# A change to a kernel

A Trainium2 kernel in raw Bass. Each change is traced through the code before it is run; then its result is given, and at the end why.

## The inputs

The reference program's inputs, by name, type and shape:

~~~text
x: float32 [2, 1024, 256]
ctx_768: float32 [2, 77, 192]
L0_attn_Wq: float32 [256, 256]
L0_attn_Wk: float32 [256, 256]
L0_attn_Wv: float32 [256, 256]
L0_attn_Wo: float32 [256, 256]
L0_attn_last_k_init: float32 [63, 16, 16]
L0_attn_last_v_init: float32 [63, 16, 16]
L0_xattn_w_q: float32 [256, 1024]
L0_xattn_w_k: float32 [192, 1024]
L0_xattn_w_v: float32 [192, 1024]
L0_xattn_w_out: float32 [1024, 256]
L0_xattn_b_out: float32 [256]
L0_ffn_shared_w1: float32 [256, 1024]
L0_ffn_shared_b1: float32 [1024]
L0_ffn_shared_w2: float32 [1024, 256]
L0_ffn_shared_b2: float32 [256]
L0_ffn_router_w: float32 [256, 8]
L0_ffn_router_b: float32 [8]
L0_ffn_exp_w1: float32 [8, 256, 1024]
L0_ffn_exp_b1: float32 [8, 1024]
L0_ffn_exp_w2: float32 [8, 1024, 256]
L0_ffn_exp_b2: float32 [8, 256]
~~~

## The kernel

This version passes the check below. Parts that the changes do not touch are left out, as marked.

~~~python
import numpy as np
import concourse.bass as bass
from concourse import mybir
from concourse.alu_op_type import AluOpType as ALU
ACT = mybir.ActivationFunctionType
AX = mybir.AxisListType
F32 = mybir.dt.float32
F32R = mybir.dt.float32r
BF16 = mybir.dt.bfloat16
I32 = mybir.dt.int32
U32 = mybir.dt.uint32
P = 128
# ... lines 13 to 15 left out
class Region:
    def __init__(self, nc, start, end):
        self.nc, self.at, self.end = nc, start, end
    def place(self, name, shape, dtype):
        size = int(np.prod(shape[1:])) * (2 if dtype == BF16 else 4)
        t = self.nc.alloc_sbuf_tensor_at(name, shape, dtype, offset=self.at)
        self.at += (size + 63) // 64 * 64
        assert self.at <= self.end, (name, self.at, self.end)
# ... lines 24 to 37 left out
def decoder_layer(nc, x, ctx, wq, wk, wv, wo, last_k, last_v, xq, xk, xv, xo, xb,
                  sw1, sb1, sw2, sb2, rw, rb, ew1, eb1, ew2, eb2, out):
    B, L, D = x.shape
    TOK = B * L
    NT = TOK // P
    TB = L // P
    W1, H, DH = last_k.shape
    W = W1 + 1
    DC = D // P
    CK, CD = ctx.shape[1:]
# ... lines 48 to 55 left out
    E, _, FF = ew1.shape
    KF = FF // P
    BLOCKS = (2 * TOK) // P + 2 * E
    HG = 4
    PAIRS = H // 2
    PR = 2 * DH
    SPAN = 2 * P
    HB = P // 2
# ... lines 64 to 70 stand in the diff
    top = nc.sbuf_usable_end
    keep = Region(nc, base, base + 24 * 1024)
    X = keep.place("X", [P, NT, D], F32)
    ident = keep.place("ident", [P, P], F32)
    identb = keep.place("identb", [P, P], BF16)
    ones = keep.place("ones", [P, P], BF16)
    before = keep.place("before", [P, P], BF16)
# ... lines 78 to 81 left out
    shared_b1 = keep.place("shared_b1", [P, KF], F32)
# ... lines 83 to 85 left out
    r1 = keep.at
# ... lines 87 to 91 left out
    WN = 2 * KF * D
    GT = 2
    GN = GT * P
    GROUPS = NT // GT
# ... lines 96 to 108 left out
    WTh = reg.place("WTh", [P, DC, 4 * D], F32R)
    WTl = reg.place("WTl", [P, DC, 4 * D], F32R)
    kinit = reg.place("kinit", [3 * PR, PAIRS, W], F32R)
# ... lines 112 to 114 left out
    flat = [reg.place(f"flat_{n}", [P, 2, DC, SPAN], F32R) for n in "qk"]
    xn = [reg.place(f"xn{i}", [P, D], F32) for i in range(2)]
    xth = reg.place("xth", [P, DC, SPAN], F32R)
    xtl = reg.place("xtl", [P, DC, SPAN], F32R)
    stats = reg.place("stats", [P, 16], F32)
    idle = Region(nc, r1 + 4 * WN, r2)
    Q = [idle.place(f"Q{i}", [3 * PR, PAIRS, 2, 2, HB], F32R) for i in range(2)]
# ... lines 122 to 128 left out
    V1 = reg.place("V1", [P, 4, D], F32)
# ... lines 130 to 192 left out
    hth = reg.place("hth", [P, KF, GN], F32R)
    reg = Region(nc, r3p, top)
    htl = reg.place("htl", [P, KF, GN], F32R)
# ... lines 196 to 206 left out
    PQ = [nc.alloc_psum_tensor(f"PQ{i}", [P, 2, 512], F32) for i in range(4)]
# ... lines 208 to 214 left out
    def split_product(pe, o, left, right, start, stop):
        (lh, ll), (rh, rl) = left, right
        pe.matmul(o, lh, rh, start=start, stop=False)
        pe.matmul(o, lh, rl, start=False, stop=False)
        return pe.matmul(o, ll, rh, start=False, stop=stop)
# ... lines 220 to 235 left out
    q_out, k_out = sem("q_out"), sem("k_out")
    q_in, k_in = [sem(f"q_in{u}") for u in range(2)], [sem(f"k_in{u}") for u in range(2)]
    c_names = ("ln", "xn", "xT", "xh", "xl", "S", "max", "exp", "rd", "nrm", "pT", "ph", "pl", "o",
# ... lines 239 to 246 left out
    f_names = ("xT", "xh", "xl", "up", "add", "act", "hT", "hh", "hl", "dn", "y")
    f = {n: sem("f_" + n) for n in f_names}
    f_x, f_st = sem("f_x"), sem("f_st")
    h_names = ("xT", "xh", "xl", "up", "act", "hh", "hl", "dn", "y")
# ... lines 251 to 255 left out
    C = CREDIT
# ... lines 257 to 263 left out
    def chunks_gone_from(bank):
        return max(m + 1 for m in range(CHUNKS) if BANK_OF[m] == bank)
# ... lines 266 to 270 left out
    def _(sp):
# ... lines 272 to 275 left out
        sp.dma_start(xk_sb[:, :, :], xk.rearrange("(c p) n -> p c n", p=CH)).then_inc(ld["xk"], 16)
        sp.dma_start(xv_sb[:, :, :], xv.rearrange("(c p) n -> p c n", p=CH)).then_inc(ld["xv"], 16)
# ... lines 278 to 290 stand in the diff
            else:
                sp.wait_ge(a["S"], C + 4 * (t - 1))
# ... lines 293 to 302 stand in the diff
            if t:
                sp.wait_ge(a["S"], C + 4 * (t - 1) + 2)
            else:
# ... lines 306 to 316 stand in the diff
                     sw1.rearrange("(c p) f -> p c f", p=P)).then_inc(ld_raw, 16)
        sp.dma_start(raw[:, DC * FF:].rearrange("p (c n) -> p c n", c=KF),
# ... lines 319 to 326 stand in the diff
            keys_in(2 * p + 1)
        slot_tiles = slots.rearrange("(t p) d -> t p d", p=P)
# ... lines 329 to 345 left out
        def load_block(i):
            at = place_of(i)
            sp.dma_start(xf_sb[:, :], slot_tiles[bass.ds(at, 1)].rearrange("t p d -> p (t d)")).then_inc(f_x, 16)
        def store_block(i):
            at = place_of(i)
            sp.dma_start(slot_tiles[bass.ds(at, 1)].rearrange("t p d -> p (t d)"), y_sb[:, :]).then_inc(f_st, 16)
# ... lines 352 to 373 left out
    def is_tile(t):
        return 0 <= t < NT
    @block.gpsimd
    def _(pool):
        pool.memset(ident[:, :], 0.0).then_inc(ident_made, 1)
# ... lines 379 to 427 left out
        for t in range(4):
            inverse_deviation(stats, a["ln"], t)
            if t == 1:
                pool.wait_ge(a["ln"], C + 8)
                pool.wait_ge(p_pe, CH_VW)
                pool.memset(Q[0][:, :, :, :, :].bitcast(F32), 0.0).then_inc(made, 1)
# ... lines 434 to 440 left out
        def first_values(t):
# ... lines 442 to 447 left out
            pool.tensor_copy(V0[u][own, :], V1[0:HB, t % 4, :]).then_inc(a["v0"], 1)
            pool.wait_ge(a["v0"], C + t + 1)
            pass_waits(pool)
            pool.tensor_copy(V0[u][prev, :], vinit[HB:P, :] if t % TB == 0 else V1[HB:P, (t - 1) % 4, :]).then_inc(a["vp"], 1)
# ... lines 452 to 482 left out
        def split_half(place, half, highs, done):
# ... lines 484 to 487 left out
            pool.tensor_tensor(low, raw[:, cols], high.bitcast(F32), ALU.subtract).then_inc(done, 1)
# ... lines 489 to 497 left out
        def cross(i, par, on):
# ... lines 499 to 502 left out
            if on[1]:
                t = i - 1
                part = bass.ds(t * (WN // NT), WN // NT)
                high, low = wts[:, 0, 0, part], wts[:, 0, 1, part]
                pool.tensor_copy(high, raw[:, part]).then_inc(c["wh"], 1)
                pool.wait_ge(c["wh"], C + t + 1)
                pool.tensor_tensor(low, raw[:, part], high.bitcast(F32), ALU.subtract).then_inc(c["wl"], 1)
# ... lines 510 to 560 left out
        for t in range(NT):
            if t and t % BURST == 0:
                pool.wait_ge(h["up"], 4 * (FRONT + t // BURST) + 1)
# ... lines 564 to 570 stand in the diff
    def self_m(t):
        return PQ[3][:, t % 2, 0:D]
    BANKS = ((PQ[0][:, 0, :], 0, 6), (PQ[0][:, 1, :], 6, 12), (PQ[1][:, 0, :], 12, XH))
    cross_x = PQ[1][:, 1, 0:D]
    cross_t = (PQ[2][:, 0, :], PQ[2][:, 1, :], PQ[3][:, 0, :])
    TCH = ((0, 4), (4, 8), (8, FC))
    cross_o = PQ[3][:, 1, 0:D]
    cross_l = PQ[3][:, 1, 512 - E:512]
    cross_x3 = PQ[1][:, 1, D:2 * D]
    up = PQ[0]
    down_t = PQ[1]
    down_y = PQ[2][:, 0, 0:D]
    ffn_x = PQ[2][:, 1, 0:D]
    pair_banks = (PQ[0][:, 0, :], PQ[0][:, 1, :], PQ[1][:, 0, :], PQ[1][:, 1, :])
    tile_banks = (PQ[2][:, 0, 0:D], PQ[3][:, 0, 0:D])
    group_x = PQ[2][:, 1, :]
    def up_banks(g):
        return pair_banks if g else (*pair_banks[:3], PQ[3][:, 0, :])
    def turned_bank(g):
        return group_x if g else PQ[1][:, 0, :]
# ... lines 591 to 593 left out
    def _(pe):
        def begins(n):
# ... lines 596 to 598 left out
            return PQ[BANK_OF[n]]
        pe.wait_ge(ident_made, 2)
        pe.wait_ge(ld["w4"], 64)
        for ch in range(DC):
            ps = begins(CH_WT + ch)
            for n in range(4):
                for r in range(DC):
                    last = pe.transpose(ps[:, n // 2, n % 2 * D + r * P:n % 2 * D + (r + 1) * P],
                                        w4[:, n, r, ch * P:(ch + 1) * P], ident[:, :])
# ... lines 608 to 615 left out
        for ch in range(2):
# ... lines 617 to 625 left out
        for p in range(H // 2):
            last = pe.transpose(ps[0:3 * PR, p // 4, p % 4 * W:(p % 4 + 1) * W],
                                kst[:, p, :, :].rearrange("p c k -> p (c k)"), ident[0:W, 0:W])
# ... lines 629 to 631 left out
        for first, w_sb, s in ((CH_K, xk_sb, "xk"), (CH_V, xv_sb, "xv")):
            pe.wait_ge(ld[s], 16)
            for ch in range(2):
                ps = begins(first + ch)
                for p in range(4):
                    o = ps[:, p // 2, p % 2 * B * CK:(p % 2 + 1) * B * CK]
                    at = (4 * ch + p) * P
                    for half in range(2):
                        last = pe.matmul(o, w_sb[:, half, at:at + P], cT[:, half, :], start=half == 0, stop=half == 1)
# ... lines 641 to 654 left out
        def value_products(n):
            b, c0 = VW_CH[n]
            ps = begins(CH_VW + n)
            for ch in range(c0, min(c0 + 4, FC)):
                M = vw_rows(ch)
                o = ps[0:M, (ch - c0) // 2, (ch - c0) % 2 * D:((ch - c0) % 2 + 1) * D]
                over = [p for p in range(HP) if 2 * CK * p < ch * P + M and 2 * CK * (p + 1) > ch * P]
                for p in over:
                    at = P + ch * P - 2 * CK * p
                    values, place = values_of(p)
                    last = pe.matmul(o, values[:, place, b, at:at + M], xo_sb[:, p, :],
                                     start=p == over[0], stop=p == over[-1])
# ... lines 667 to 701 stand in the diff
            t, s = n // 4, n % 4
            q, second, g = t % 2, s // 2, s % 2
            if s == 0:
                pe.wait_ge(q_in[q], 192 * (t // 2 + 1))
                pe.wait_ge(k_in[q], 48 * (t // 2 + 1))
                if t % TB == 0:
                    pe.wait_ge(a_k0, t // TB + 1)
            if n == 0:
                pe.wait_ge(p_act, CH_VW + 4)
                pe.wait_ge(p_dve, CH_VW + 4)
            pe.wait_ge(a["exp"], C + n - 1)
            ps = self_s[:, s % 2, :]
            turn = 1 if second or q else 0
            pe.matmul(ps, identb[:, :], window[:, turn, :, :, :].rearrange("p j e n -> p (j e n)"), start=True, stop=False)
            for j in range(4):
                p = 4 * g + j
                if second:
# ... lines 719 to 721 left out
                last = pe.matmul(ps[:, j * P:(j + 1) * P], Q[q][:, p, second, :, :].rearrange("p e n -> p (e n)"), blocks,
                                 start=False, stop=j == 3)
            last.then_inc(a["S"], 1)
        def transposed(n):
# ... lines 726 to 731 left out
            for j in range(4):
                last = pe.transpose(self_t[:, s % 2, j * P:(j + 1) * P], prob[s][:, j, :], ident[:, :])
            last.then_inc(a["tr"], 1)
        def output(n):
# ... lines 736 to 743 left out
            at = (s % 2 * 2 + s // 2) * P
            for j in range(4):
                p = 4 * (s % 2) + j
                left = V1[:, t % 4, 32 * p:32 * p + 32] if s >= 2 else V0[t % 2][:, 32 * p:32 * p + 32]
                last = pe.matmul(self_o(t)[32 * j:32 * j + 32, at:at + P], left, pt[s % 2][:, j, :], start=True, stop=True)
            last.then_inc(a["pv"], 1)
        def projected_out(t):
            pe.wait_ge(a["ol"], C + t + 1)
            for g in range(DC):
                last = split_product(pe, self_m(t), [m[:, g, :, :].rearrange("p b n -> p (b n)") for m in (oth, otl)],
                                     (WTh[:, g, 3 * D:4 * D], WTl[:, g, 3 * D:4 * D]), g == 0, g == 1)
            last.then_inc(a["op"], 1)
        def self_attention(i):
            t, p = i - 1, (i + 1) // 2
            odd = i % 2 == 1
            begins_pair = p < NT // 2
            has_values = not odd and i < NT
            for s in range(4):
# ... lines 762 to 764 left out
                if 0 <= n - 3 < 4 * NT:
                    output(n - 3)
                if 0 <= n - 2 < 4 * NT:
# ... lines 768 to 776 stand in the diff
                    projected_out(t - 2)
                if has_values and s == 2:
                    values(i // 2, 1)
                    if i // 2 + 1 < NT // 2:
                        inputs_turned(i // 2 + 1)
        pe.wait_ge(p_act, CH_VW)
# ... lines 783 to 791 stand in the diff
        value_products(3)
        inputs_turned(1)
        value_products(4)
        value_products(5)
        sweep_self_attention(self_attention)
        pe.wait_ge(a["x1"], C + NT)
        def cross(i, par, on):
            if on[2]:
                batch = bass.ds((i - 2) // TB, 1)
                pe.wait_ge(c["xh"], C + i - 1)
                pe.wait_ge(c["xl"], C + i - 1)
                for k, (ps, h0, h1) in enumerate(BANKS):
                    pe.wait_ge(c["exp"], C + (i - 3) * 3 + k + 1)
                    for ch in range(DC):
                        right = [m[:, batch, ch, h0 * CK:h1 * CK].rearrange("p b n -> p (b n)") for m in (Ah, Al)]
                        last = split_product(pe, ps[:, 0:(h1 - h0) * CK], (xt2h[:, ch, :], xt2l[:, ch, :]),
                                             right, ch == 0, ch == 1)
                    last.then_inc(c["S"], 1)
            if on[1]:
                pe.wait_ge(c["xn"], C + i)
                pe.wait_ge(c["xl"], C + i - 1)
                pe.wait_ge(c["x3"], C + i - 5)
                for ch in range(DC):
                    last = pe.transpose(cross_x[:, ch * P:(ch + 1) * P], xn2[:, ch * P:(ch + 1) * P], ident[:, :])
                last.then_inc(c["xT"], 1)
            if on[4]:
# ... lines 818 to 821 left out
                for k, (c0, c1) in enumerate(TCH):
                    pe.wait_ge(c["pl"], C + (i - 4) * 3 + k + 1)
                    for n in range(c0, c1):
                        M = vw_rows(n)
                        right = [m[0:M, batch, n, :].rearrange("p b d -> p (b d)") for m in (VWh, VWl)]
                        last = split_product(pe, cross_o, (pth[0:M, n, :], ptl[0:M, n, :]), right, n == 0, n == FC - 1)
                last.then_inc(c["o"], 1)
            if on[5]:
                pe.wait_ge(c["xn3"], C + i - 4)
                if on[1]:
                    pe.wait_ge(c["xl"], C + i)
# ... lines 833 to 836 left out
            if on[3]:
                pe.wait_ge(c["nrm"], C + i - 2)
                flat = prob2[1 - par][:, :, :].rearrange("p h k -> p (h k)")
                for k, (c0, c1) in enumerate(TCH):
                    pe.wait_ge(c["pl"], C + (i - 4) * 3 + k + 1)
                    for n in range(c0, c1):
                        M = vw_rows(n)
                        last = pe.transpose(cross_t[k][0:M, (n - c0) * P:(n - c0 + 1) * P], flat[:, n * P:n * P + M], ident[:, :])
# ... lines 845 to 861 left out
        def group_transposes(g):
# ... lines 863 to 866 left out
            pe.wait_ge(c["x3c"], C + GT * (g + 1))
            pe.wait_ge(h["xl"], g)
            for m in range(GT):
                for ch in range(DC):
                    last = pe.transpose(turned_bank(g)[:, ch * GN + m * P:ch * GN + (m + 1) * P],
                                        XN3[:, GT * g + m, ch * P:(ch + 1) * P], ident[:, :])
            last.then_inc(h["xT"], 1)
        def group_up(g, pairs=range(4)):
            pe.wait_ge(h["xl"], g + 1)
            for pair in pairs:
                bank = up_banks(g)[pair]
                for k in range(2):
                    for ch in range(DC):
                        at = ch * FF + (2 * pair + k) * P
                        left = [wts[:, 0, part, at:at + P] for part in range(2)]
                        o = bank[:, k * GN:(k + 1) * GN]
                        pe.matmul(o, left[0], gxh[:, ch, :], start=ch == 0, stop=False)
                        pe.matmul(o, left[0], gxl[:, ch, :], start=False, stop=False)
# ... lines 885 to 901 stand in the diff
        def second_up():
            pe.wait_ge(c["pl"], C + 3 * NT)
# ... lines 904 to 911 left out
        def routed_up(e):
            place = 1 + e % 2
            for n in range(2):
                for ch in range(DC):
                    at = ch * FF + n * 512
                    last = split_product(pe, up[:, n, :], (fxh[:, ch, :], fxl[:, ch, :]),
                                         [wts[:, place, part, at:at + 512] for part in range(2)], ch == 0, ch == 1)
                last.then_inc(f["up"], 1)
        def routed_transposes(i):
            pe.wait_ge(f_x, i * 16 + 16)
            for ch in range(DC):
                last = pe.transpose(ffn_x[:, ch * P:(ch + 1) * P], xf_sb[:, ch * P:(ch + 1) * P], ident[:, :])
            last.then_inc(f["xT"], 1)
        def routed_down(e, i):
            place = 1 + e % 2
            pe.wait_ge(f["hl"], C + i * 2 + 2)
            pe.wait_ge(f["y"], C + i)
            for k in range(KF):
                at = DC * FF + k * D
                last = split_product(pe, down_y, (hth[:, k, 0:P], htl[:, k, 0:P]),
                                     [wts[:, place, part, at:at + D] for part in range(2)], k == 0, k == KF - 1)
            last.then_inc(f["dn"], 1)
        def routed_turns(i):
            for n in range(2):
                pe.wait_ge(f["act"], C + i * 2 + n + 1)
                for k in range(4):
                    last = pe.transpose(down_t[:, n, k * P:(k + 1) * P], hact[:, (4 * n + k) * P:(4 * n + k + 1) * P], ident[:, :])
# ... lines 939 to 945 left out
        pe.wait_ge(h["y"], GT * FRONT)
        routed_transposes(0)
        begin = 0
        for e in range(E):
            end = pe.value_load(ends[0:1, e:e + 1], min_val=2 * (e + 1), max_val=BLOCKS)
            pe.wait_ge(w1_split, e + 1)
            pe.wait_ge(f["xl"], C + begin + 1)
# ... lines 953 to 958 left out
            with pe.Fori(begin + 1, end) as i:
                pe.wait_ge(f["xl"], C + i + 1)
# ... lines 961 to 964 left out
            begin = end
        routed_down(E - 1, begin - 1)
        pe.wait_ge(f["y"], C + begin)
# ... lines 968 to 973 left out
    def _(act):
        def copy(o, i, scale=1.0):
            return nc.scalar.activation(o, i, ACT.Copy, scale=scale)
# ... lines 977 to 984 left out
        copy(kst[:, :, 0, :].bitcast(F32R), lastk[:, :, :].rearrange("w (a e) d -> w a (e d)", e=2)).then_inc(ks_hi, 1)
        for ch in range(DC):
            act.wait_ge(p_pe, CH_WT + ch + 1)
            copy(WTh[:, ch, :], PQ[BANK_OF[CH_WT + ch]][:, :, :].rearrange("p a n -> p (a n)")).then_inc(p_act, 1)
        act.wait_ge(p_pe, CH_CT + 1)
        copy(cT[:, 0, :], PQ[BANK_OF[CH_CT]][0:CH, 0, 0:B * CK]).then_inc(p_act, 1)
        for ch in range(2):
            act.wait_ge(p_pe, CH_WQ + ch + 1)
            copy(wqT[:, 4 * ch:4 * ch + 2, :], PQ[BANK_OF[CH_WQ + ch]][:, 0, :].rearrange("p (a d) -> p a d", a=2)).then_inc(p_act, 1)
        act.wait_ge(p_pe, CH_KI + 1)
        copy(kinit[:, 0:4, :], PQ[BANK_OF[CH_KI]][0:3 * PR, 0, 0:4 * W].rearrange("p (a w) -> p a w", a=4)).then_inc(p_act, 1)
        act.wait_ge(kv_made, 3)
        for first in (CH_K, CH_V):
            for ch in range(2):
                act.wait_ge(p_pe, first + ch + 1)
                for q in range(2):
                    for r in range(2):
                        half = slice(r * XD, (r + 1) * XD)
                        src = PQ[BANK_OF[first + ch]][half, 0, q * B * CK:(q + 1) * B * CK].rearrange("p (b k) -> p b k", b=B)
                        p = 4 * ch + q
                        if first == CH_K:
                            last = copy(KB[half, :, p, r * CK:(r + 1) * CK], src, XD ** -0.5)
                        else:
                            values, place = values_of(p)
                            last = copy(values[half, place, :, P + r * CK:P + (r + 1) * CK], src)
                last.then_inc(p_act, 1)
        for n in range(8):
            b, ch, half = n // 4, n // 2 % 2, n % 2
            act.wait_ge(p_pe, CH_A + n + 1)
            copy(Ah[:, b, ch, half * HALF:(half + 1) * HALF].rearrange("p (a n) -> p a n", a=2),
                 PQ[BANK_OF[CH_A + n]][:, :, 0:HALF // 2]).then_inc(p_act, 1)
        def values_high(n):
            b, c0 = VW_CH[n]
            act.wait_ge(p_pe, CH_VW + n + 1)
            ps = PQ[BANK_OF[CH_VW + n]]
            if c0 == 0:
                act.wait_ge(vw_biased, b + 1)
            if c0 + 4 <= FC:
                last = copy(VWh[:, b, c0:c0 + 4, :].rearrange("p (a c) d -> p a (c d)", a=2), ps[:, :, :])
            else:
                copy(VWh[:, b, c0, :], ps[:, 0, 0:D])
                last = copy(VWh[0:FLAST, b, c0 + 1, :], ps[0:FLAST, 0, D:2 * D])
            last.then_inc(p_act, 1)
# ... lines 1028 to 1044 stand in the diff
            act.wait_ge(a["tr"], C + n - 3)
            for j in range(4):
                u = 4 * s + j
# ... lines 1048 to 1050 left out
        def evicted(n):
            act.wait_ge(a["tr"], C + n + 1)
            act.wait_ge(a["pv"], C + n - 1)
            copy(pt[1][:, :, :].rearrange("p j n -> p (j n)"), self_t[:, 1, :]).then_inc(a["ev1"], 1)
# ... lines 1055 to 1057 left out
            nc.scalar.activation(of0[:, :, :, :].rearrange("p g b n -> p (g b) n"), self_o(t).rearrange("p (c e n) -> p e c n", c=4, e=2)[:, 0, :, :],
                                 ACT.Copy, scale=owner[:, 0:1]).then_inc(a["of0"], 1)
        def self_attention(i):
# ... lines 1061 to 1067 stand in the diff
                evicted(4 * t - 1)
# ... lines 1069 to 1075 stand in the diff
                exponentials(4 * t + 2)
            if not odd and i // 2 + 1 < NT // 2:
                x_high(i // 2 + 1)
            if is_tile(t):
                evicted(4 * t + 1)
                exponentials(4 * t + 3)
# ... lines 1082 to 1090 stand in the diff
        values_high(4)
        values_high(5)
        act.wait_ge(owner_made, 2)
        sweep_self_attention(self_attention)
        act.wait_ge(a["x1"], C + NT)
        def cross(i, par, on):
            if on[6]:
                act.wait_ge(c["xn3"], C + i - 5)
                copy(XN3[:, bass.ds(i - 6, 1), :].rearrange("p t d -> p (t d)"), XN3c[:, :]).then_inc(c["x3c"], 1)
# ... lines 1100 to 1102 left out
            for k, (ps, h0, h1) in enumerate(BANKS):
# ... lines 1104 to 1109 left out
                if on[1] and k == 0:
                    act.wait_ge(c["xT"], C + i)
                    act.wait_ge(c["S"], C + (i - 1) * 3)
                    copy(xt2h[:, :, :], cross_x.rearrange("p (c n) -> p c n", c=DC)).then_inc(c["xh"], 1)
            if on[5]:
                act.wait_ge(c["x3T"], C + i - 4)
                copy(x3t[:, :, :], cross_x3.rearrange("p (c n) -> p c n", c=DC)).then_inc(c["x3"], 1)
            if on[3]:
                act.wait_ge(c["o"], C + i - 3)
                for k, (c0, c1) in enumerate(TCH):
                    act.wait_ge(c["pT"], C + (i - 3) * 3 + k + 1)
                    if k < 2:
                        last = copy(pth[:, c0:c1, :], cross_t[k].rearrange("p (a n) -> p a n", a=4))
                    else:
                        copy(pth[:, c0, :], cross_t[k][:, 0:P])
                        last = copy(pth[0:FLAST, c0 + 1, :], cross_t[k][0:FLAST, P:2 * P])
                    last.then_inc(c["ph"], 1)
        def group(g):
            act.wait_ge(h["xT"], g + 1)
            copy(gxh[:, :, :].rearrange("p c n -> p (c n)"), turned_bank(g)).then_inc(h["xh"], 1)
        def group_high(g, pair):
            act.wait_ge(h["act"], 2 * (4 * g + pair) + 2)
            if g:
                act.wait_ge(h["dn"], GT * g)
            copy(hth[:, 2 * pair:2 * pair + 2, :].rearrange("p k n -> p (k n)"), up_banks(g)[pair]).then_inc(h["hh"], 1)
# ... lines 1135 to 1170 left out
        def routed_x(i):
            act.wait_ge(f["xT"], C + i + 1)
            copy(fxh[:, :, :], ffn_x.rearrange("p (c n) -> p c n", c=DC)).then_inc(f["xh"], 1)
        def routed(i):
# ... lines 1175 to 1177 left out
            for n in range(2):
                act.wait_ge(f["hT"], C + i * 2 + n + 1)
                copy(hth[:, 4 * n:4 * n + 4, 0:P], down_t[:, n, :].rearrange("p (a n) -> p a n", a=4)).then_inc(f["hh"], 1)
# ... lines 1181 to 1185 left out
        act.wait_ge(f["dn"], C + total)
# ... lines 1187 to 1191 left out
    def _(dve):
        def less_high(o, whole, high):
            return dve.tensor_tensor(o, whole, high.bitcast(F32), ALU.subtract)
# ... lines 1195 to 1198 left out
        less_high(kst[:, :, 1, :], lastk[:, :, :].rearrange("w (a e) d -> w a (e d)", e=2), kst[:, :, 0, :]).then_inc(ks_lo, 1)
        for ch in range(DC):
            dve.wait_ge(p_act, CH_WT + ch + 1)
            less_high(WTl[:, ch, :], PQ[BANK_OF[CH_WT + ch]][:, :, :].rearrange("p a n -> p (a n)"), WTh[:, ch, :]).then_inc(p_dve, 1)
        dve.wait_ge(p_pe, CH_CT + 1)
        dve.tensor_copy(cT[:, 1, :], PQ[BANK_OF[CH_CT]][0:CH, 1, 0:B * CK]).then_inc(p_dve, 1)
        for ch in range(2):
            dve.wait_ge(p_pe, CH_WQ + ch + 1)
            dve.tensor_copy(wqT[:, 4 * ch + 2:4 * ch + 4, :], PQ[BANK_OF[CH_WQ + ch]][:, 1, :].rearrange("p (a d) -> p a d", a=2)).then_inc(p_dve, 1)
        dve.wait_ge(p_pe, CH_KI + 1)
        dve.tensor_copy(kinit[:, 4:8, :], PQ[BANK_OF[CH_KI]][0:3 * PR, 1, 0:4 * W].rearrange("p (a w) -> p a w", a=4)).then_inc(p_dve, 1)
# ... lines 1210 to 1230 left out
        def values_low(n):
# ... lines 1232 to 1238 left out
            if c0 + 4 <= FC:
                last = less_high(VWl[:, b, c0:c0 + 4, :].rearrange("p (a c) d -> p a (c d)", a=2), ps[:, :, :],
                                 VWh[:, b, c0:c0 + 4, :].rearrange("p (a c) d -> p a (c d)", a=2))
            else:
                less_high(VWl[:, b, c0, :], ps[:, 0, 0:D], VWh[:, b, c0, :])
                last = less_high(VWl[0:FLAST, b, c0 + 1, :], ps[0:FLAST, 0, D:2 * D], VWh[0:FLAST, b, c0 + 1, :])
# ... lines 1245 to 1261 left out
        def normalized_self(t):
            dve.wait_ge(a["ln"], C + t * 4 + 4)
            dve.wait_ge(a["xT"], C + t // 2)
            dve.tensor_scalar(xn[t % 2][:, :], tile_of(t), stats[:, 6:7], stats[:, 8:9], ALU.subtract, ALU.mult).then_inc(a["xn"], 1)
# ... lines 1266 to 1278 left out
        dve.tensor_scalar(owner[:, 1:2], owner[:, 0:1], -1.0, 1.0, ALU.mult, ALU.add).then_inc(owner_made, 1)
        dve.wait_ge(owner_made, 2)
# ... lines 1281 to 1300 stand in the diff
            dve.tensor_reduce(negm[:, t % 2, 4 * s:4 * s + 4], self_s[:, s % 2, :].rearrange("p (j n) -> p j n", j=4),
                              AX.X, ALU.max, negate=True).then_inc(a["max"], 1)
# ... lines 1303 to 1319 left out
        def first_keys(t):
            if t:
                dve.wait_ge(a["S"], C + 4 * t)
                dve.wait_ge(k_in[1], 48 * (t // 2))
            dve.tensor_copy(K[:, :, 3, :], kinit[:, :, :]).then_inc(a_k0, 1)
        def self_attention(i):
            t, p = i - 1, (i + 1) // 2
            odd = i % 2 == 1
            if is_tile(t):
# ... lines 1329 to 1337 stand in the diff
            if is_tile(t):
                peaks(4 * t + 1)
                inverse_sums(4 * t)
            if odd and is_tile(i + 4):
                normalized_self(i + 4)
            if is_tile(t - 2):
                added(t - 2)
            if is_tile(t):
# ... lines 1346 to 1355 stand in the diff
            if not odd and i < NT:
                if i // 2 + 1 < NT // 2:
                    x_low(i // 2 + 1)
                values_kept(i // 2)
                if is_tile(i + 4):
                    normalized_self(i + 4)
            if not odd and is_tile(i) and i % TB == 0:
# ... lines 1363 to 1368 left out
        dve.wait_ge(p_pe, CH_VW)
        first_keys(0)
# ... lines 1371 to 1381 stand in the diff
        moments(4)
        variance(4)
# ... lines 1384 to 1391 left out
        done = 0
        def route(ins):
            nonlocal done
            done += 1
            ins.then_inc(rt, 1)
            return done
        def split_group(g):
            dve.wait_ge(h["xh"], g + 1)
            less_high(gxl[:, :, :].rearrange("p c n -> p (c n)"), turned_bank(g), gxh[:, :, :].rearrange("p c n -> p (c n)")).then_inc(h["xl"], 1)
        def group_low(g, pair):
            dve.wait_ge(h["hh"], 4 * g + pair + 1)
            less_high(htl[:, 2 * pair:2 * pair + 2, :].rearrange("p k n -> p (k n)"), up_banks(g)[pair],
                      hth[:, 2 * pair:2 * pair + 2, :].rearrange("p k n -> p (k n)")).then_inc(h["hl"], 1)
        def cross(i, par, on):
            def low(k):
# ... lines 1407 to 1410 left out
                if k < 2:
                    last = less_high(ptl[:, c0:c1, :], cross_t[k].rearrange("p (a n) -> p a n", a=4), pth[:, c0:c1, :])
                else:
                    less_high(ptl[:, c0, :], cross_t[k][:, 0:P], pth[:, c0, :])
                    last = less_high(ptl[0:FLAST, c0 + 1, :], cross_t[k][0:FLAST, P:2 * P], pth[0:FLAST, c0 + 1, :])
# ... lines 1416 to 1466 left out
            if on[1]:
                dve.wait_ge(c["xh"], C + i)
                less_high(xt2l[:, :, :], cross_x.rearrange("p (c n) -> p c n", c=DC), xt2h[:, :, :]).then_inc(c["xl"], 1)
# ... lines 1470 to 1487 left out
            if on[0]:
                normalized(i).then_inc(c["xn"], 1)
# ... lines 1490 to 1522 left out
        def blocks_of_experts():
# ... lines 1524 to 1534 left out
            end = sums[1][:, E:]
# ... lines 1536 to 1541 left out
        def group_rows(g, final=False):
            for m, bank in enumerate(tile_banks):
# ... lines 1544 to 1547 left out
                dve.wait_ge(h["dn"], t + 1)
                dve.wait_ge(c["b2"], C + t + 1)
                dve.tensor_tensor(X[:, t, :], bank, X[:, t, :], ALU.add).then_inc(h["y"], 1)
# ... lines 1551 to 1558 left out
        def routed_split(i):
            dve.wait_ge(f["xh"], C + i + 1)
            less_high(fxl[:, :, :], ffn_x.rearrange("p (c n) -> p c n", c=DC), fxh[:, :, :]).then_inc(f["xl"], 1)
        def routed_rows(e, i):
            dve.wait_ge(f["dn"], C + i + 1)
            dve.wait_ge(f_st, i * 16 + C)
            dve.tensor_tensor(y_sb[:, :], down_y, b2_all[:, e % 2, :], ALU.add).then_inc(f["y"], 1)
        def routed(e, i, rows):
# ... lines 1567 to 1572 left out
            for n in range(2):
                dve.wait_ge(f["hh"], C + i * 2 + n + 1)
                less_high(htl[:, 4 * n:4 * n + 4, 0:P], down_t[:, n, :].rearrange("p (a n) -> p a n", a=4),
                          hth[:, 4 * n:4 * n + 4, 0:P]).then_inc(f["hl"], 1)
        dve.wait_ge(rt_done, 1)
        routed_split(0)
        begin = 0
        for e in range(E):
            end = dve.value_load(ends[0:1, e:e + 1], min_val=2 * (e + 1), max_val=BLOCKS)
# ... lines 1582 to 1588 left out
            begin = end
# ... lines 1590 to 1642 left out
~~~

## The check

Each version is built for the chip and then run in the instruction-level simulator with its race detector on. The run must end, and the outputs must be finite and agree with the reference within bounds. A version can fail by a data race, a semaphore race, a deadlock, NaN or inf, wrong values, a read of memory that it has not written, or a refusal by the build. The simulator fills memory that was never written with NaN and refuses most reads of bytes that still belong to an earlier tile.

## Change 1, to the kernel above

~~~diff
--- before.py
+++ after.py
@@ -64,7 +64,8 @@
     CAP = TOK // P
     SLOTS = E * CAP + 2
     slots = nc.dram_tensor("slots", [SLOTS * P, D], F32, kind="Internal").ap()
-    turned = nc.dram_tensor("turned", [2, NT // 2, 2, PAIRS, PR, SPAN], F32, kind="Internal").ap()
+    turned_k = nc.dram_tensor("turned_k", [NT // 2, 2, PAIRS, PR, SPAN], F32, kind="Internal").ap()
+    turned_q = nc.dram_tensor("turned_q", [NT // 2, PR, 2, PAIRS, 2, 2, HB], F32, kind="Internal").ap()
     xf = x.rearrange("b l d -> (b l) d").rearrange("(t p) d -> p t d", p=P)
     of = out.rearrange("b l d -> (b l) d").rearrange("(t p) d -> p t d", p=P)
     base = (nc.sbuf_base + 63) // 64 * 64
@@ -278,13 +279,18 @@
         sp.dma_start(X[:, 0:2, :], xf[:, 0:2, :]).then_inc(ld["x"], 16)
         sp.dma_start(xo_sb[:, :, :], xo.rearrange("(c p) n -> p c n", p=P)).then_inc(ld["xo"], 16)
         sp.dma_start(X[:, 2:NT, :], xf[:, 2:NT, :]).then_inc(ld["x2"], 16)
-        def rows_out(which, s, done, p):
-            sp.wait_ge(s, C + p + 1)
-            sp.dma_start(turned[which, p].rearrange("s (g j) r n -> (j r) s g n", g=DC),
-                         flat[which][:, :, :, :].bitcast(F32)).then_inc(done, 16)
+        def queries_out(p):
+            sp.wait_ge(a["lq"], C + p + 1)
+            for j in range(4):
+                sp.dma_start(turned_q[p].rearrange("r s (g j) b u n -> j r (s g) (b u n)", j=4)[j],
+                             flat[0][j * PR:(j + 1) * PR, :, :, :].rearrange("r s g n -> r (s g) n").bitcast(F32)).then_inc(q_out, 16)
+        def keys_out(p):
+            sp.wait_ge(a["lk"], C + p + 1)
+            sp.dma_start(turned_k[p].rearrange("s (g j) r n -> (j r) s g n", g=DC),
+                         flat[1][:, :, :, :].bitcast(F32)).then_inc(k_out, 16)
         def queries_in(t):
             p, u = t // 2, t % 2
-            sp.wait_ge(q_out, 16 * (p + 1))
+            sp.wait_ge(q_out, 64 * (p + 1))
             if t < 2:
                 sp.wait_ge(made, 2)
                 sp.wait_ge(v_made, 1)
@@ -293,10 +299,8 @@
             for c, part in enumerate((0, 0, 1)):
                 for e in range(2):
                     rows = slice(c * PR + e * DH, c * PR + (e + 1) * DH)
-                    for second in range(2):
-                        at = u * P + second * HB
-                        sp.dma_start(Q[u][rows, :, second, e, :].bitcast(F32),
-                                     turned[0, p, part, :, e * DH:(e + 1) * DH, at:at + HB].rearrange("h r n -> r h n")).then_inc(q_in[u], 16)
+                    sp.dma_start(Q[u][rows, :, :, e, :].rearrange("r h b n -> r (h b) n").bitcast(F32),
+                                 turned_q[p, e * DH:(e + 1) * DH, part, :, :, u, :].rearrange("r h b n -> r (h b) n")).then_inc(q_in[u], 16)
         def keys_in(t):
             p, u = t // 2, t % 2
             sp.wait_ge(k_out, 16 * (p + 1))
@@ -306,11 +310,11 @@
                 sp.wait_ge(a_k0, 1)
             for c, part in enumerate((0, 1, 0)):
                 sp.dma_start(K[c * PR:(c + 1) * PR, :, 2 * u:2 * u + 2, :].rearrange("p h b n -> p h (b n)").bitcast(F32),
-                             turned[1, p, part, :, :, u * P:(u + 1) * P].rearrange("h r n -> r h n")).then_inc(k_in[u], 16)
-        rows_out(1, a["lk"], k_out, 0)
+                             turned_k[p, part, :, :, u * P:(u + 1) * P].rearrange("h r n -> r h n")).then_inc(k_in[u], 16)
+        queries_out(0)
+        keys_out(0)
+        queries_in(0)
         keys_in(0)
-        rows_out(0, a["lq"], q_out, 0)
-        queries_in(0)
         queries_in(1)
         sp.wait_ge(p_pe, CHUNKS)
         sp.dma_start(raw[:, 0:DC * FF].rearrange("p (c f) -> p c f", c=DC),
@@ -319,8 +323,8 @@
                      sw2.rearrange("(c p) n -> p c n", p=P)).then_inc(ld_raw, 16)
         keys_in(1)
         for p in range(1, NT // 2):
-            rows_out(1, a["lk"], k_out, p)
-            rows_out(0, a["lq"], q_out, p)
+            queries_out(p)
+            keys_out(p)
             queries_in(2 * p)
             keys_in(2 * p)
             queries_in(2 * p + 1)
@@ -564,7 +568,7 @@
             for k, y in enumerate((ya, yb)):
                 pool.indirect_dma_start(y[:, t, :], None, slots,
                                         bass.IndirectOffsetOnAxis(dest[:, t, k:k + 1], 0)).then_inc(g_y[t], 16)
-    self_x, self_kv = PQ[0][:, 0, :], PQ[0][:, 1, :]
+    self_qv, self_kx = PQ[0][:, 0, :], PQ[0][:, 1, :]
     self_s, self_t = PQ[1], PQ[2]
     def self_o(t):
         return PQ[3][:, t % 2, :]
@@ -667,35 +671,38 @@
             last.then_inc(p_pe, 1)
         def inputs_turned(p):
             pe.wait_ge(a["xn"], C + 2 * p + 2)
-            pe.wait_ge(a["lq"], C + p)
+            pe.wait_ge(a["lk"], C + p)
             for u in range(2):
                 for ch in range(DC):
-                    last = pe.transpose(self_x[:, ch * SPAN + u * P:ch * SPAN + (u + 1) * P], xn[u][:, ch * P:(ch + 1) * P], ident[:, :])
+                    last = pe.transpose(self_kx[:, ch * SPAN + u * P:ch * SPAN + (u + 1) * P], xn[u][:, ch * P:(ch + 1) * P], ident[:, :])
             last.then_inc(a["xT"], 1)
         def columns(o, m, begin, end):
             parts = [(g, ch, left, right) for g in range(DC) for ch in range(DC) for left, right in ((0, 0), (0, 1), (1, 0))]
             for g, ch, left, right in parts[begin:end]:
                 at = m * D + g * P
-                last = pe.matmul(o[:, g * SPAN:(g + 1) * SPAN], (WTh, WTl)[left][:, ch, at:at + P], (xth, xtl)[right][:, ch, :],
+                rows = (xth, xtl)[right][:, ch, :]
+                if m == 0:
+                    rows = rows.rearrange("p (u b n) -> p b u n", u=2, b=2)
+                last = pe.matmul(o[:, g * SPAN:(g + 1) * SPAN], (WTh, WTl)[left][:, ch, at:at + P], rows,
                                  start=ch == 0 and left == right == 0, stop=ch == 1 and left == 1)
             return last
         def keys(p, begin, end):
+            last = columns(self_kx, 1, begin, end)
+            if end == 12:
+                last.then_inc(a["k"], 1)
+        def queries(p, begin, end):
             if begin == 0:
                 pe.wait_ge(a["xh"], C + p + 1)
                 pe.wait_ge(a["xl"], C + p + 1)
                 pe.wait_ge(a["v"], C + p)
-            last = columns(self_kv, 1, begin, end)
-            if end == 12:
-                last.then_inc(a["k"], 1)
-        def queries(p, begin, end):
-            last = columns(self_x, 0, begin, end)
+            last = columns(self_qv, 0, begin, end)
             if end == 12:
                 last.then_inc(a["q"], 1)
         def values(p, u):
             if u == 0:
-                pe.wait_ge(a["lk"], C + p + 1)
+                pe.wait_ge(a["lq"], C + p + 1)
             for ch in range(DC):
-                last = split_product(pe, self_kv[:, u * D:(u + 1) * D], [m[:, ch, u * P:(u + 1) * P] for m in (xth, xtl)],
+                last = split_product(pe, self_qv[:, u * D:(u + 1) * D], [m[:, ch, u * P:(u + 1) * P] for m in (xth, xtl)],
                                      (WTh[:, ch, 2 * D:3 * D], WTl[:, ch, 2 * D:3 * D]), ch == 0, ch == 1)
             last.then_inc(a["vq"], 1)
         def scores(n):
@@ -768,9 +775,9 @@
                     transposed(n - 2)
                 if odd and begins_pair:
                     if s < 2:
-                        keys(p, (0, 8)[s], (8, 12)[s])
+                        queries(p, (0, 8)[s], (8, 12)[s])
                     else:
-                        queries(p, (0, 8)[s - 2], (8, 12)[s - 2])
+                        keys(p, (0, 8)[s - 2], (8, 12)[s - 2])
                 if has_values and s == 0:
                     values(i // 2, 0)
                 if s == 1 and is_tile(t - 2):
@@ -783,9 +790,9 @@
         pe.wait_ge(p_dve, CH_VW)
         inputs_turned(0)
         value_products(0)
+        queries(0, 0, 12)
+        value_products(1)
         keys(0, 0, 12)
-        value_products(1)
-        queries(0, 0, 12)
         value_products(2)
         values(0, 0)
         values(0, 1)
@@ -885,17 +892,18 @@
                         last = pe.matmul(o, left[1], gxh[:, ch, :], start=False, stop=ch == 1)
                 last.then_inc(h["up"], 1)
         def group_down(g, tiles=range(GT)):
-            for m in tiles:
-                bank = tile_banks[m]
-                pe.wait_ge(h["y"], GT * (g - 1) + m + 1) if g else None
-                for k in range(KF):
-                    if m == 0 and k % 2 == 0:
-                        pe.wait_ge(h["hl"], 4 * g + k // 2 + 1)
+            if g:
+                pe.wait_ge(h["y"], GT * (g - 1) + tiles[-1] + 1)
+            for k in range(KF):
+                if tiles[0] == 0 and k % 2 == 0:
+                    pe.wait_ge(h["hl"], 4 * g + k // 2 + 1)
+                for m in tiles:
                     rows = slice(m * P, (m + 1) * P)
-                    last = split_product(pe, bank, (hth[:, k, rows], htl[:, k, rows]),
+                    last = split_product(pe, tile_banks[m], (hth[:, k, rows], htl[:, k, rows]),
                                          [wts[:, 0, part, DC * FF + k * D:DC * FF + (k + 1) * D] for part in range(2)],
                                          k == 0, k == KF - 1)
-                last.then_inc(h["dn"], 1)
+                    if k == KF - 1:
+                        last.then_inc(h["dn"], 1)
         def first_up():
             pe.wait_ge(c["wl"], C + NT)
             group_up(0, (0, 1))
@@ -1028,17 +1036,17 @@
         def x_high(p):
             act.wait_ge(a["xT"], C + p + 1)
             act.wait_ge(a["vq"], C + 2 * p)
-            copy(xth[:, :, :], self_x.rearrange("p (c n) -> p c n", c=DC)).then_inc(a["xh"], 1)
+            copy(xth[:, :, :], self_kx.rearrange("p (c n) -> p c n", c=DC)).then_inc(a["xh"], 1)
         def keys_high(p):
             act.wait_ge(a["k"], C + p + 1)
             if p:
                 act.wait_ge(k_out, 16 * p)
-            copy(flat[1][:, 0, :, :], self_kv.rearrange("p (g n) -> p g n", g=DC)).then_inc(a["hk"], 1)
+            copy(flat[1][:, 0, :, :], self_kx.rearrange("p (g n) -> p g n", g=DC)).then_inc(a["hk"], 1)
         def queries_high(p):
             act.wait_ge(a["q"], C + p + 1)
             if p:
-                act.wait_ge(q_out, 16 * p)
-            copy(flat[0][:, 0, :, :], self_x.rearrange("p (g n) -> p g n", g=DC), DH ** -0.5).then_inc(a["hq"], 1)
+                act.wait_ge(q_out, 64 * p)
+            copy(flat[0][:, 0, :, :], self_qv.rearrange("p (g n) -> p g n", g=DC), DH ** -0.5).then_inc(a["hq"], 1)
         def exponentials(n):
             t, s = n // 4, n % 4
             act.wait_ge(a["max"], C + n + 1)
@@ -1061,7 +1069,7 @@
             t, p = i - 1, (i + 1) // 2
             odd = i % 2 == 1
             if not odd and i < NT:
-                queries_high(i // 2)
+                keys_high(i // 2)
             if is_tile(t):
                 exponentials(4 * t)
             if is_tile(t - 1):
@@ -1069,7 +1077,7 @@
             if is_tile(t):
                 exponentials(4 * t + 1)
             if odd and p < NT // 2:
-                keys_high(p)
+                queries_high(p)
             if is_tile(t - 1):
                 evens(t - 1)
             if is_tile(t):
@@ -1082,9 +1090,9 @@
         act.wait_ge(made, 1)
         x_high(0)
         values_high(0)
+        queries_high(0)
+        values_high(1)
         keys_high(0)
-        values_high(1)
-        queries_high(0)
         values_high(2)
         values_high(3)
         x_high(1)
@@ -1281,20 +1289,20 @@
         dve.wait_ge(made, 1)
         def x_low(p):
             dve.wait_ge(a["xh"], C + p + 1)
-            less_high(xtl[:, :, :], self_x.rearrange("p (c n) -> p c n", c=DC), xth[:, :, :]).then_inc(a["xl"], 1)
+            less_high(xtl[:, :, :], self_kx.rearrange("p (c n) -> p c n", c=DC), xth[:, :, :]).then_inc(a["xl"], 1)
         def keys_low(p):
             dve.wait_ge(a["hk"], C + p + 1)
-            less_high(flat[1][:, 1, :, :], self_kv.rearrange("p (g n) -> p g n", g=DC), flat[1][:, 0, :, :]).then_inc(a["lk"], 1)
+            less_high(flat[1][:, 1, :, :], self_kx.rearrange("p (g n) -> p g n", g=DC), flat[1][:, 0, :, :]).then_inc(a["lk"], 1)
         def queries_low_part(p):
             dve.wait_ge(a["hq"], C + p + 1)
-            dve.scalar_tensor_tensor(flat[0][:, 1, :, :], self_x.rearrange("p (g n) -> p g n", g=DC), DH ** -0.5,
+            dve.scalar_tensor_tensor(flat[0][:, 1, :, :], self_qv.rearrange("p (g n) -> p g n", g=DC), DH ** -0.5,
                                      flat[0][:, 0, :, :].bitcast(F32), ALU.mult, ALU.subtract).then_inc(a["lq"], 1)
         def values_kept(p):
             dve.wait_ge(a["vq"], C + 2 * p + 2)
             if p >= 2:
                 dve.wait_ge(a["pv"], C + 4 * (2 * p - 2))
                 dve.wait_ge(a["vp"], C + 2 * p - 2)
-            dve.tensor_copy(V1[:, 2 * p % 4:2 * p % 4 + 2, :].rearrange("p t d -> p (t d)"), self_kv).then_inc(a["v"], 1)
+            dve.tensor_copy(V1[:, 2 * p % 4:2 * p % 4 + 2, :].rearrange("p t d -> p (t d)"), self_qv).then_inc(a["v"], 1)
         def peaks(n):
             t, s = n // 4, n % 4
             dve.wait_ge(a["S"], C + n + 1)
@@ -1329,9 +1337,10 @@
                 peaks(4 * t)
             if is_tile(t - 1):
                 inverse_sums(4 * t - 1)
+            if not odd and i < NT:
+                keys_low(i // 2)
+            if is_tile(t - 1):
                 evicted(4 * t - 2)
-            if not odd and i < NT:
-                queries_low_part(i // 2)
             if is_tile(i + 4):
                 moments(i + 4)
                 variance(i + 4)
@@ -1346,10 +1355,10 @@
                 peaks(4 * t + 2)
                 inverse_sums(4 * t + 1)
                 evicted(4 * t)
+            if odd and p < NT // 2:
+                queries_low_part(p)
             if is_tile(t - 1):
                 gathered(t - 1)
-            if odd and p < NT // 2:
-                keys_low(p)
             if is_tile(t):
                 peaks(4 * t + 3)
                 inverse_sums(4 * t + 2)
@@ -1371,11 +1380,11 @@
         dve.memset(Q[1][:, :, :, :, :].bitcast(F32), 0.0).then_inc(v_made, 1)
         values_low(0)
         normalized_self(2)
-        keys_low(0)
+        queries_low_part(0)
         moments(3)
         variance(3)
         values_low(1)
-        queries_low_part(0)
+        keys_low(0)
         normalized_self(3)
         values_low(2)
         values_kept(0)
~~~

### Trace

1. The hunks, in order.
- Scratch: `turned` becomes `turned_k` and `turned_q`. The latter has shape [NT//2, PR, 2, PAIRS, 2, 2, HB].
- SP output: `rows_out` becomes `queries_out` (four DMAs on `q_out`) and `keys_out` (one on `k_out`). The `q_out` wait goes from 16 to 64 per pair.
- `queries_in`: the `for second` loop is gone, with one DMA per (c, e) on `q_in[u]`.
- `keys_in` reads `turned_k`. The prologue and loop put queries before keys.
- PSUM: `self_x`, `self_kv` become `self_qv` (PQ[0] bank 0: queries, values) and `self_kx` (PQ[0] bank 1: turned x, keys).
- PE: waits swap between `lq` and `lk`, the query moving operand is permuted to (b u n), and queries run before keys.
- PE `group_down`: k is now outermost, with one `h["y"]` wait.
- ACT and DVE: banks are renamed, `q_out` waits are 64 * p, and keys and queries swap places in prologue and sweep.

2. Shapes of the query store. Four j of PR rows fill 128 partitions, so PR = 32, DH = 16, PAIRS = 8, and SPAN = 256. The source `flat[0][j * PR:(j + 1) * PR, ...]` as `r (s g) n` is [32, 4, 256]. In `turned_q[p]`, s has stride 8*256 = 2048 and g, after splitting off j, has stride 4*256 = 1024 with count 2, so (s g) merges. (b u n) is 256 contiguous elements. The destination is [32, 4, 256]. The sizes agree, and partitions come from dim 0 only.

3. Shapes of the query load. `Q[u][rows, :, :, e, :]` has h stride 256 and b stride 128, so (h b) merges into [16, 16, 64]. The source `turned_q[p, e*DH:.., part, :, :, u, :]` likewise has h stride 256 and b stride 128, giving [16, 16, 64]. For u = 0 and b = 1 the element is token 64..127 of tile 0, because `columns` feeds `"p (u b n) -> p b u n"`. That matches the old `at = u * P + second * HB`. The data mapping is right.

4. Does the matmul accept that operand? The moving operand is [128, 2, 2, 64] and the output [128, 256], 256 elements each. It is an SBUF read with partition in dim 0 and 256 columns into one bank. Whether the builder insists on equal ranks is not shown by any printed line, so this stays a small open risk.

5. Does every wait on `q_in` still match its count? Before, `queries_in(t)` made 3 values of c, times 2 of e, times 2 of second: 12 DMAs, adding 192. After, the loop is
`for c, part in enumerate((0, 0, 1)):` / `for e in range(2):` with one `.then_inc(q_in[u], 16)`.
That is 6 DMAs, adding 96. The reader in `scores`, printed outside every hunk and so unchanged, is
`pe.wait_ge(q_in[q], 192 * (t // 2 + 1))`.
For t = 0 it wants `q_in[0]` >= 192. After `queries_in(0)` the value is 96.

6. Could a later load supply the missing 96? The next one on `q_in[0]` is `queries_in(2)`, in the loop at p = 1. Before it, SP must pass `keys_in(1)`, which takes the branch `if t: sp.wait_ge(a["S"], C + 4 * (t - 1) + 2)`, so it waits for S at C + 2. `a["S"]` is raised above C only by `last.then_inc(a["S"], 1)` in `scores`, and `scores(0)` stands behind the 192 wait. Even past that, `queries_in(2)` takes `else: sp.wait_ge(a["S"], C + 4 * (t - 1))` = C + 4, again from tile 0's scores. The cycle is: PE waits for q_in 192, SP waits for S, and S waits for PE. `queries_in(1)` raises `q_in[1]`, a different semaphore, and gives no help. The old count of 192 was exactly the 12 printed DMAs, so no unseen increment made up part of it.

7. Does anything stop the run before that point? SP: `queries_out(0)` waits for lq at C + 1. PE runs `inputs_turned(0)`, `value_products(0)`, `queries(0, 0, 12)`. ACT runs `x_high(0)`, `values_high(0)`, `queries_high(0)`. DVE runs `queries_low_part(0)` after `values_low(0)` and `normalized_self(2)`, the latter needing xT at C + 1, already made. `a["lq"]` rises. Then come `value_products(1)`, `keys(0, 0, 12)`, `keys_high(0)` and `keys_low(0)` in the same order on all three engines. `values(0, 0)` waits for lq at C + 1, which is met. `inputs_turned(1)` waits for lk at C + 1, also met. The prologue flows through to the sweep.

8. Banks in the new assignment. Bank 0: queries(p) waits `a["v"]` at C + p, so the DVE copy of earlier values is finished. ACT waits q, DVE waits hq, PE values wait lq, and `values_kept` waits vq at C + 2p + 2. Bank 1: transposes wait lk at C + p, `x_high` waits xT, and `x_low` waits xh. `keys` has lost its own xh and xl waits, but `queries(p, 0, ..)` holds them and precedes it on PE, so DVE has finished reading bank 1. `keys_high` waits k, `keys_low` waits hk. No pair of engines is left unordered on either bank.

9. `flat[0]` reuse. `queries_high(p)` waits `q_out` at 64 * p, and each pair adds 4 * 16 = 64. The next pair's stores need lq at C + p + 1, which lies behind that wait, so increments of two pairs never mix. `queries_in` waits 64 * (p + 1) before reading DRAM, after all four stores. This agrees with the Trainium skill's page on DMA, where only the full increment shows that the data has landed. Keys keep one DMA and 16.

10. `k_in`: three DMAs add 48, and `scores` waits 48 * (t // 2 + 1). The count agrees, which makes the `q_in` disagreement stand alone.

11. `group_down`: for tiles (0, 1) the two accumulation groups alternate by k but lie in `PQ[2][:, 0]` and `PQ[3][:, 0]`. By the Trainium skill's page on PSUM, a first matmul clears bits only in its own bank, so neither disturbs the other. `h["dn"]` rises for m = 0 and then m = 1 at the last k, in the order `group_rows` reads. The wait at tiles[-1] covers the lower tile too. Some callers are left out, but this lies well after the stall.

12. Weighing. The certain fault on every schedule is the first `scores(0)`: it waits for 192 while only 96 can arrive, and SP sits in `keys_in(1)` waiting for S. No race or wrong value is found before it. A builder refusal of the rank-4 moving operand is the only competitor, and a weak one. The forecast is a deadlock between PE and SP at the start of self-attention.

Verdict before the run: it deadlocks (chance of passing: 3 in 100).

### Result

The version deadlocked.

~~~text
DeadlockException: Deadlock detected!
simulate(): machine quiescent with 11 timeline(s) still parked — deadlock:
  Core 0: SP waits for PE, PE waits for SP.
  The program has branches, so an instruction said to be still to come may never run.
  Core 0: SP is stuck at I-219 (DMACopy, kernel.py:312): a_S (Sem142) is 64 and must be >= 66. PE I-2121 (Matmult, kernel.py:729) would add 1, but comes 7 instructions after I-2114, where PE is stuck; 63 more instructions would add to it.
  Core 0: PE is stuck at I-2114 (EventSemaphore, just before kernel.py:722): q_in0 (Sem160) is 96 and must be >= 192. SP I-231 (DMACopy, kernel.py:302) would add 16, but comes 9 instructions after I-219, where SP is stuck; 41 more instructions would add to it.
  Core 0: ACT is stuck at I-7041 (EventSemaphore, just before kernel.py:1056): a_max (Sem143) is 64 and must be >= 65. DVE I-8396 (TensorReduce, kernel.py:1309) would add 1, but DVE is stuck at it; 63 more instructions would add to it.
  Core 0: DVE is stuck at I-8396 (TensorReduce, kernel.py:1309): a_S (Sem142) is 64 and must 
~~~

## Trying a fix

Step 5 found the stall: `q_in0` is 96 and PE needs 192, since `queries_in` now issues six DMAs. The PE wait must ask for 96 per use. Separately, `group_down` for group 0 now writes `PQ[3][:, 0]` before `hl` covers pair 3, which `up_banks(0)` keeps there.

~~~diff
--- before.py
+++ after.py
@@ -710,5 +710,5 @@
             q, second, g = t % 2, s // 2, s % 2
             if s == 0:
-                pe.wait_ge(q_in[q], 192 * (t // 2 + 1))
+                pe.wait_ge(q_in[q], 96 * (t // 2 + 1))
                 pe.wait_ge(k_in[q], 48 * (t // 2 + 1))
                 if t % TB == 0:
@@ -900,4 +900,6 @@
                 for m in tiles:
                     rows = slice(m * P, (m + 1) * P)
+                    if g == 0 and m == 1 and k == 0:
+                        pe.wait_ge(h["hl"], 4)
                     last = split_product(pe, tile_banks[m], (hth[:, k, rows], htl[:, k, rows]),
                                          [wts[:, 0, part, DC * FF + k * D:DC * FF + (k + 1) * D] for part in range(2)],
~~~

Six DMAs of 16 give exactly 96 per tile on each `q_in`, so the first scores can start and SP gets its `a["S"]` counts. The added wait for `h["hl"]` at 4 keeps tile 1 of group 0 off the bank until pair 3 has been read; all its producers precede it without needing this PE work. The main risk is a left-out wait on `q_out` or `q_in`, or a left-out caller of `group_down` whose order no longer fits. Chance of passing: 82 in 100.

The patched version passed the check.

The run confirms that 96 per use cures the stall and that the patched version passes; it was not run on a chip. The claim that `group_down` "now writes `PQ[3][:, 0]` before `hl` covers pair 3" holds only if a left-out caller gives group 0 both tiles at once. That was a guess, and no run showed the fault. If the callers give tile 0 and then tile 1 in separate calls, PE has already passed `h["hl"]` at 4 in the call for tile 0, and the added wait orders nothing more. If one call gives both tiles, the wait is needed, because the loop itself has then waited only for `h["hl"]` at 1 before it writes tile 1's bank.

## Why change 1 failed

The deciding rule comes from the code: a wait must not ask for more than the increments that can precede it. Before the change, the inner loop over `second` doubled the loads of each tile, so the sum met the wait exactly. The new count still holds PE until all six loads have landed. The debugging page of the Trainium skill names unsatisfiable waits as a cause of hangs, so a chip would hang too (not run).

The trace in hindsight. The forecast was right. Steps 5 and 6 decided it, by the count of the loads and by the cycle through `keys_in(1)`, and both hold. The message also fits the count: 42 increments of `q_in[0]` were still to come, seven tiles of six. The doubt of step 4 about the permuted moving operand is settled for the build and the simulator: the failing version was built, and the patched version keeps that operand. Step 11 rested on callers of `group_down` that are left out, and did not weigh that `up_banks(0)` shares `PQ[3][:, 0, :]` with `tile_banks[1]`. No run showed a second fault.

To carry over. When a change merges or splits the DMAs that raise one semaphore, recount the increments per round and compare them with every wait on that semaphore, including waits that stand outside the diff.
